# A change to a kernel

A Trainium2 kernel in raw Bass. Each change is traced through the code before it is run; then its result is given, and at the end why.

## The inputs

The reference program's inputs, by name, type and shape:

~~~text
x: float32 [128, 128, 512]
adj: float32 [128, 128]
L0_gnn_Wq: float32 [512, 512]
L0_gnn_bq: float32 [512]
L0_gnn_Wk: float32 [512, 512]
L0_gnn_bk: float32 [512]
L0_gnn_Wv: float32 [512, 512]
L0_gnn_bv: float32 [512]
L0_gnn_Wo: float32 [512, 512]
L0_gnn_bo: float32 [512]
L1_gnn_Wq: float32 [512, 512]
L1_gnn_bq: float32 [512]
L1_gnn_Wk: float32 [512, 512]
L1_gnn_bk: float32 [512]
L1_gnn_Wv: float32 [512, 512]
L1_gnn_bv: float32 [512]
~~~

## The kernel

This version passes the check below. Parts that the changes do not touch are left out, as marked.

~~~python
from contextlib import ExitStack
import concourse.bass as bass
from concourse import mybir
F32 = mybir.dt.float32
F32R = mybir.dt.float32r
ALU = mybir.AluOpType
ACT = mybir.ActivationFunctionType
P = 128
NODES = 128
D = 512
H = 8
HD = D // H
HB = 4
HALVES = H // HB
NC = D // P
GB = 2
T = GB * NODES
SCALE = 1.0 / 8.0
EPS = 1e-5
SQ = 32
BLK = P // SQ
MASKED = -1000000000.0
BIG = 3.0e38
WEIGHTS = ["q0", "k0", "v0", "o0", "q1", "k1", "v1"]
N_STAGE = 6
DVE_W = 2
FIRST_W = 6
assert HD * 2 == P and NC * 2 == H and HB == NC
def adj_resnorm_kernel(nc, x_tok, x_feat, adj, wts, biases, out):
    G = x_feat.shape[0]
    def live(group):
        return not isinstance(group, int) or 0 <= group < G
    with ExitStack() as ctx:
        def sb(name, shape, dt=F32):
            return ctx.enter_context(nc.sbuf_tensor(name, shape, dt))
        def ps(name, shape):
            return ctx.enter_context(nc.psum_tensor(name, shape, F32))
        def sem(name):
            return ctx.enter_context(nc.semaphore(name))
# ... lines 40 to 48 left out
        x_res = sb("x_res", [P, GB, D])
# ... lines 50 to 54 left out
        at_hi = sb("at_hi", [P, NC, NODES], F32R)
        at_lo = sb("at_lo", [P, NC, NODES], F32R)
# ... lines 57 to 80 left out
        ps_proj = [ps(f"ps_proj{i}", [P, 512]) for i in range(2)]
# ... lines 82 to 117 left out
        blocks_set = [sem(f"blocks_set{l}") for l in range(2)]
        probt_in = [sem(f"probt_in{l}") for l in range(2)]
        att_done = [sem(f"att_done{l}") for l in range(2)]
        at_hi_set = sem("at_hi_set")
        at_lo_set = sem("at_lo_set")
        wo_done = sem("wo_done")
        at1_set = sem("at1_set")
        back_done = sem("back_done")
        sum_set = [sem(f"sum_set{l}") for l in range(2)]
        stats_set = [sem(f"stats_set{l}") for l in range(2)]
        mean_set = [sem(f"mean_set{l}") for l in range(2)]
        eps_set = [sem(f"eps_set{l}") for l in range(2)]
        rstd_set = [sem(f"rstd_set{l}") for l in range(2)]
        ln_set = [sem(f"ln_set{l}") for l in range(2)]
        x1_blocks_set = sem("x1_blocks_set")
        x1t_in = sem("x1t_in")
        x1_hi_set = sem("x1_hi_set")
        x1_lo_set = sem("x1_lo_set")
        x1_res_set = sem("x1_res_set")
        def need(eng, semaphore, value):
            if not isinstance(value, int) or value > 0:
                eng.wait_ge(semaphore, value)
        def steps(eng, phase_a, phase_b, last_steps, between=None):
            for g in range(3):
                phase_a(g)
                if g == 0 and between:
                    between()
                phase_b(g)
            with eng.Fori(3, G) as g:
                phase_a(g)
                phase_b(g)
            last_steps()
        def emptied(g, u):
            def of_layer(l, group, i):
                if i < 4:
                    return (q_lo_set if i < 2 else k_raw_set)[l], group * 2 + i % 2 + 1
                return v_set[l], group * 2 + i - 3
            if u < 6:
                return live(g) and of_layer(0, g, u)
            if u in (11, 13):
                return live(g) and (sum_set[0], g * 2 + (u - 11) // 2 + 1)
            return live(g - 1) and of_layer(1, g - 1, 5 if u == 12 else u - 6)
        def need_bank(eng, g, u):
            for back in range(2, 14, 2):
                s, n = (g, u - back) if u >= back else (g - 1, u - back + 14)
                if isinstance(s, int) and s < 0:
                    return
                last = emptied(s, n)
                if last:
                    eng.wait_ge(*last)
                    return
        def k_block(part, i, e):
            return part[e * HD:(e + 1) * HD, :, 2 * i:2 * i + 2, e, :]
        def k_source(e):
            return k_raw[e * HD:(e + 1) * HD].rearrange("p c (b n) -> p b c n", b=GB)
        def x1_part(part, b):
            return part[1][:, :, b * NODES:(b + 1) * NODES].rearrange("p c (n t) -> p c n t", n=BLK)
        block = ctx.enter_context(nc.Block())
        @block.sync
        def _(sp):
            sp.dma_start(xt_raw, x_feat[0]).then_inc(raw_in, 16)
            halves = [(n, half) for n in WEIGHTS for half in range(2)]
            for i, (n, half) in enumerate(halves):
                if i >= N_STAGE:
                    sp.wait_ge(w_hi_set, i - N_STAGE + 1)
                    sp.wait_ge(w_lo_set, i - N_STAGE + 1)
                sp.dma_start(stage[i % N_STAGE].rearrange("p (c n) -> p c n", c=2),
                             wts[n].rearrange("(c p) n -> p c n", p=P)[:, 2 * half:2 * half + 2, :]
                             ).then_inc(staged[i % N_STAGE], 16)
                if i == FIRST_W + 1:
                    sp.dma_start(x_res[:], x_tok[0]).then_inc(x_in, 16)
            def phase_a(g):
                if live(g - 2):
                    carry_blocks(1, g - 2, 0)
                if live(g - 1):
                    carry_x1(g - 1, 1)
                if live(g) and not (isinstance(g, int) and g == 0):
                    need(sp, ln_set[0], g * 2)
                    sp.dma_start(x_res[:], x_tok[g]).then_inc(x_in, 16)
                if live(g - 2):
                    carry_blocks(1, g - 2, 1)
                    store(g - 2, 0)
            def carry_blocks(l, group, b):
                if l == 0 and live(group - 2):
                    sp.wait_ge(att_done[1], (group - 2) * 2 + b + 1)
                elif l == 1 and live(group + 1):
                    sp.wait_ge(att_done[0], (group + 1) * 2 + b + 1)
                else:
                    need(sp, att_done[l], group * 2 + b - 1)
                sp.sem_inc(sp_passed, 1)
                m = group + 1 if l == 1 else group - 1
                if b == 1 and live(m) and (l == 1 or not live(group - 2)):
                    sp.wait_ge(x1_hi_set, m * 2 + 1)
                    sp.sem_inc(sp_passed, 1)
                    sp.wait_ge(x1_lo_set, m * 2 + 1)
                    sp.sem_inc(sp_passed, 1)
                sp.wait_ge(blocks_set[l], group * 4 + 2 * b + 2)
                for n in range(BLK):
                    sp.dma_start(prob_t[b][:, n].rearrange("p e c q -> p (e c q)"),
                                 blocks_t[n * SQ:(n + 1) * SQ].rearrange("p n e c q -> p n (e c q)")
                                 ).then_inc(probt_in[l], 16)
            def carry_x1(m, b):
                if b == 0:
                    sp.wait_ge(att_done[0], m * 2 + 2)
                    sp.sem_inc(sp_passed, 1)
                sp.wait_ge(x1_blocks_set, m * 2 + b + 1)
                for n in range(BLK):
                    sp.dma_start(x1_turned[b][:, n].rearrange("p c t -> p (c t)"),
                                 x1_blocks[b][n * SQ:(n + 1) * SQ].rearrange("p (n k) -> p n k", n=BLK)
                                 ).then_inc(x1t_in, 16)
            def load_raw(g):
                need(sp, x0_hi_set, g)
                need(sp, x0_lo_set, g)
                sp.sem_inc(sp_passed, 1)
                if live(g - 2):
                    sp.wait_ge(x1_hi_set, (g - 1) * 2)
                    sp.sem_inc(sp_passed, 1)
                    sp.wait_ge(x1_lo_set, (g - 1) * 2)
                    sp.sem_inc(sp_passed, 1)
                if live(g - 3):
                    for b in range(GB):
                        sp.wait_ge(y_out[b], (g - 2) * 16)
                        sp.sem_inc(sp_passed, 1)
                sp.dma_start(xt_raw, x_feat[g]).then_inc(raw_in, 16)
            def store(j, b):
                sp.wait_ge(ln_set[1], j * 2 + b + 1)
                sp.dma_start(out[j, b], y[:, b, :]).then_inc(y_out[b], 16)
            def phase_b(g):
                y_unused = not live(g - 2)
                if y_unused and live(g + 1):
                    load_raw(g + 1)
                if live(g):
                    carry_blocks(0, g, 0)
                    carry_blocks(0, g, 1)
                if live(g - 2):
                    store(g - 2, 1)
                if not y_unused and live(g + 1):
                    load_raw(g + 1)
                if live(g):
                    carry_x1(g, 0)
            def last_steps():
                carry_x1(G - 1, 1)
                carry_blocks(1, G - 2, 0)
                carry_blocks(1, G - 2, 1)
                store(G - 2, 0)
                carry_blocks(1, G - 1, 0)
                store(G - 2, 1)
                carry_blocks(1, G - 1, 1)
                store(G - 1, 0)
                store(G - 1, 1)
            for g in range(3):
# ... lines 269 to 279 left out
        def _(pe):
            def project_t(l, ps_out, w, chunks, done):
                for i, m in enumerate(chunks):
                    cols = slice(m * P, m * P + P)
                    for c in range(NC):
                        parts = [(w_hi[w], xt_hi[l]), (w_hi[w], xt_lo[l]), (w_lo[w], xt_hi[l])]
                        for n, (wp, xp) in enumerate(parts):
                            last = pe.matmul(ps_out[:, i * T:(i + 1) * T], wp[:, c, cols], xp[:, c, :],
                                             start=(c == 0 and n == 0), stop=(c == NC - 1 and n == 2))
                last.then_inc(done, 1)
            def project(ps_out, hi, lo, w, done):
                for c in range(NC):
                    parts = [(hi(c), w_hi[w]), (hi(c), w_lo[w]), (lo(c), w_hi[w])]
                    for n, (xp, wp) in enumerate(parts):
                        last = pe.matmul(ps_out[:, :], xp, wp[:, c, :],
                                         start=(c == 0 and n == 0), stop=(c == NC - 1 and n == 2))
                last.then_inc(done, 1)
            def unit(l, g, u, group, i):
                need_bank(pe, g, u)
                bank = ps_proj[u % 2]
                if i < 4:
                    project_t(l, bank, ("q" if i < 2 else "k") + str(l), (2 * (i % 2), 2 * (i % 2) + 1), qk_done[l])
                else:
                    tok = slice((i - 4) * NODES, (i - 3) * NODES)
                    project(bank, lambda c: xt_hi[l][:, c, tok], lambda c: xt_lo[l][:, c, tok], f"v{l}", v_done[l])
            def scores(l, group, b, banks_free, count):
                pe.wait_ge(q_lo_set[l], group * 2 + 2)
                pe.wait_ge(k_lo_even_set[l], group * 2 + 2)
                pe.wait_ge(k_lo_odd_set[l], group * 2 + 2)
                tok = slice(b * NODES, (b + 1) * NODES)
                for i in range(HALVES):
                    need(pe, banks_free, count + 2 * b + i + 1)
                    for c in (2 * i, 2 * i + 1):
                        ps_pair = ps_score[b][i][:, 2 * (c % 2):2 * (c % 2) + 2, :]
                        parts = [(q_hi, k_hi), (q_hi, k_lo), (q_lo, k_hi)]
                        for n, (qp, kp) in enumerate(parts):
                            last = pe.matmul(ps_pair, qp[:, c, tok], kp[:, b, c], start=(n == 0), stop=(n == 2))
                    last.then_inc(score_done[l], 1)
            def attend(l, group, b):
                pe.wait_ge(probt_in[l], (group * 2 + b + 1) * 16 * BLK)
                pe.wait_ge(v_set[l], group * 2 + b + 1)
                for c in range(NC):
                    for e in range(2):
                        h = 2 * c + e
                        last = pe.matmul(ps_att[e * HD:(e + 1) * HD, c * NODES:(c + 1) * NODES],
                                         v[l][b][:, h * HD:(h + 1) * HD], prob_t[b][:, :, h // HB, h % HB, :],
                                         start=True, stop=True)
                last.then_inc(att_done[l], 1)
            def transpose_back(j, b):
                pe.wait_ge(at1_set, j * 2 + b + 1)
                need(pe, sum_set[1], j * 2 + b)
                for c in range(NC):
                    last = pe.transpose(ps_turn[:, c, :], at1[b][:, c * NODES:(c + 1) * NODES], ident[:])
                last.then_inc(back_done, 1)
            def phase_a(g):
                j, m = g - 2, g - 1
                att, proj = live(j), live(g)
                def layer0_unit(i):
                    if proj:
                        if i == 0:
                            pe.wait_ge(x0_hi_set, g + 1)
                            pe.wait_ge(x0_lo_set, g + 1)
                        if isinstance(g, int) and g == 0 and i % 2 == 0:
                            pe.wait_ge(w_hi_set, i + 2)
                            pe.wait_ge(w_lo_set, i + 2)
                        unit(0, g, i, g, i)
                if att:
                    free = (masked_set[0], m * 4) if live(m) else (masked_set[1], j * 4 - 4)
                    scores(1, j, 0, *free)
                    scores(1, j, 1, *free)
                layer0_unit(0)
                layer0_unit(1)
                layer0_unit(2)
                layer0_unit(3)
                if att:
                    if live(m):
                        need(pe, at_hi_set, g * 2)
                        need(pe, at_lo_set, g * 2)
                    else:
                        need(pe, at1_set, j * 2)
                    attend(1, j, 0)
                layer0_unit(4)
                if att:
                    transpose_back(j, 0)
                layer0_unit(5)
                if att:
                    pe.wait_ge(at1_set, j * 2 + 1)
                    attend(1, j, 1)
            def phase_b(g):
                j, m = g - 2, g - 1
                att, proj = live(g), live(m)
                def layer1_unit(i):
                    if proj:
                        if i == 0:
                            pe.wait_ge(x1_hi_set, m * 2 + 2)
                            pe.wait_ge(x1_lo_set, m * 2 + 2)
                        if isinstance(g, int) and g == 1 and i == 0:
                            pe.wait_ge(w_hi_set, 2 * len(WEIGHTS))
                            pe.wait_ge(w_lo_set, 2 * len(WEIGHTS))
                        unit(1, g, (6, 7, 8, 9, 10, 12)[i], m, i)
                def wo(b):
                    pe.wait_ge(at_hi_set, g * 2 + b + 1)
                    pe.wait_ge(at_lo_set, g * 2 + b + 1)
                    u = 11 + 2 * b
                    need_bank(pe, g, u)
                    project(ps_proj[u % 2], lambda c: at_hi[:, c, :], lambda c: at_lo[:, c, :], "o0", wo_done)
                if att:
                    free = (masked_set[1], j * 4) if live(j) else (masked_set[0], g * 4 - 4)
                    scores(0, g, 0, *free)
                if live(j):
                    transpose_back(j, 1)
                if att:
                    scores(0, g, 1, *free)
                layer1_unit(0)
                layer1_unit(1)
                layer1_unit(2)
                layer1_unit(3)
                if att:
                    if isinstance(g, int) and g == 0:
                        pe.wait_ge(bo_set, 1)
                    if live(j):
                        pe.wait_ge(at1_set, j * 2 + 2)
                    else:
                        need(pe, at_hi_set, g * 2)
                        need(pe, at_lo_set, g * 2)
                    attend(0, g, 0)
                layer1_unit(4)
                if att:
                    wo(0)
                    attend(0, g, 1)
                layer1_unit(5)
                if att:
                    wo(1)
            def last_steps():
                j, m = G - 2, G - 1
                def layer1_unit(i):
                    unit(1, G, (6, 7, 8, 9, 10, 12)[i], m, i)
                scores(1, j, 0, masked_set[0], m * 4)
                scores(1, j, 1, masked_set[0], m * 4)
                pe.wait_ge(x1_hi_set, m * 2 + 2)
                pe.wait_ge(x1_lo_set, m * 2 + 2)
                layer1_unit(0)
                layer1_unit(1)
                layer1_unit(2)
                pe.wait_ge(at_hi_set, G * 2)
                pe.wait_ge(at_lo_set, G * 2)
                attend(1, j, 0)
                layer1_unit(3)
                transpose_back(j, 0)
                attend(1, j, 1)
                layer1_unit(4)
                transpose_back(j, 1)
                scores(1, m, 0, masked_set[1], m * 4 - 4)
                scores(1, m, 1, masked_set[1], m * 4 - 4)
                layer1_unit(5)
                for b in range(GB):
                    pe.wait_ge(at1_set, m * 2 + b)
                    attend(1, m, b)
                    transpose_back(m, b)
            def bias_product():
                pe.wait_ge(ident_set, 2)
                pe.wait_ge(bv_split, 2)
                pe.wait_ge(w_hi_set, FIRST_W + 2)
                pe.wait_ge(w_lo_set, FIRST_W + 2)
                project(ps_att, lambda c: at_hi[:, c, :], lambda c: at_lo[:, c, :], "o0", bv_wo_done)
            steps(pe, phase_a, phase_b, last_steps, bias_product)
        @block.scalar
        def _(act):
# ... lines 448 to 456 left out
            def weight_high(i):
                n, half = halves[i]
                act.wait_ge(staged[i % N_STAGE], 16 * (i // N_STAGE + 1))
                act.wait_ge(w_hi_set, i)
                act.activation(w_hi[n][:, 2 * half:2 * half + 2, :].rearrange("p c n -> p (c n)"),
                               stage[i % N_STAGE], ACT.Copy).then_inc(w_hi_set, 1)
# ... lines 463 to 465 left out
            def zero_k():
                act.wait_ge(zeros_set, 1)
                for part in (k_hi, k_lo):
                    for b in range(GB):
                        act.activation(part[:, b].rearrange("p c e n -> p (c e n)"), x1[:].rearrange("p b n -> p (b n)"),
                                       ACT.Copy).then_inc(zeros_set, 1)
            def qk_out(l, u, group, i, taken_by, times, split_by, halves_split):
# ... lines 473 to 478 left out
                for n in range(2):
                    m = 2 * (i % 2) + n
                    src = ps_proj[u % 2][:, n * T:(n + 1) * T]
                    if i < 2:
                        dst = q_hi[:, m, :]
                    else:
                        dst = k_raw[:, n, :].rearrange("p (b j n) -> p b n j", b=GB, n=SQ)
                        src = src.rearrange("p (b n j) -> p b n j", b=GB, j=BLK)
                    bias = (bq_col if i < 2 else bk_col)[l]
                    last = act.activation(dst, src, ACT.Identity, bias=bias[:, m:m + 1])
                last.then_inc((q_hi_set if i < 2 else k_raw_set)[l], 1)
            def v_out(l, u, group, b, used_by, times):
                act.wait_ge(v_done[l], group * 2 + b + 1)
                need(act, att_done[used_by], times)
                act.activation(v[l][b][:], ps_proj[u % 2][:, :], ACT.Copy).then_inc(v_set[l], 1)
            def exps(l, group, b, i):
                act.wait_ge(masked_set[l], group * 4 + 2 * b + i + 1)
                for n in range(HB):
                    last = act.activation(prob[b][:, i, n, :], prob[b][:, i, n, :], ACT.Exp,
                                          bias=neg_max[l][b][:, i, n:n + 1], scale=-1.0,
                                          accum_out=row_sum[l][b][:, i, n:n + 1])
                last.then_inc(exp_set[l], 1)
            def x1_high(m, b):
                act.wait_ge(x1t_in, (m * 2 + b + 1) * 16 * BLK)
                need(act, qk_done[1], m * 4)
                need(act, v_done[1], m * 2)
                act.activation(x1_part(xt_hi, b), x1_turned[b].rearrange("p n c t -> p c n t"), ACT.Copy
                               ).then_inc(x1_hi_set, 1)
            def at1_copy(j, b):
                act.wait_ge(att_done[1], j * 2 + b + 1)
                act.wait_ge(blocks_set[1], j * 4 + 2 * b + 2)
                act.activation(at1[b], ps_att[:], ACT.Copy).then_inc(at1_set, 1)
            def phase_a(g):
                j, m = g - 2, g - 1
                att, proj, xt = live(j), live(g), live(m)
                def q_or_k(i):
                    if proj:
                        l, last = (1, j) if att else (0, g - 1)
                        qk_out(0, i, g, i, l, last * 4 + 4,
                               *((0, g * 2 + 1) if i == 3 else (l, last * 2 + 2)))
                def at1_out(b):
                    if att:
                        at1_copy(j, b)
                def more_weights(i):
                    if isinstance(g, int) and g == 0:
                        weight_high(FIRST_W + 2 * i)
                        weight_high(FIRST_W + 2 * i + 1)
                if att:
                    exps(1, j, 0, 0)
                    exps(1, j, 0, 1)
                q_or_k(0)
                if xt:
                    x1_high(m, 0)
                if isinstance(g, int) and g == 0:
                    zero_k()
                if att:
                    exps(1, j, 1, 0)
                q_or_k(1)
                if att:
                    exps(1, j, 1, 1)
                more_weights(0)
                q_or_k(2)
                more_weights(1)
                q_or_k(3)
                more_weights(2)
                more_weights(3)
                at1_out(0)
                if xt:
                    x1_high(m, 1)
                if proj:
                    v_out(0, 4, g, 0, *((1, j * 2 + 1) if att else (0, g * 2 - 1)))
                    v_out(0, 5, g, 1, 0, g * 2)
            def phase_b(g):
                j, m = g - 2, g - 1
                att, proj = live(g), live(m)
                def q_or_k(i):
                    if proj:
                        l, last = (0, g) if att else (1, m - 1)
                        qk_out(1, 6 + i, m, i, l, last * 4 + 4,
                               *((1, m * 2 + 1) if i == 3 else (l, last * 2 + 2)))
                def at_high(b):
                    if att:
                        act.wait_ge(att_done[0], g * 2 + b + 1)
                        need(act, wo_done, g * 2 + b)
                        act.activation(at_hi[:].rearrange("p c n -> p (c n)"), ps_att[:], ACT.Copy
                                       ).then_inc(at_hi_set, 1)
                if live(j):
                    at1_copy(j, 1)
# ... lines 567 to 571 left out
                    exps(0, g, 1, 0)
                q_or_k(1)
                if att:
                    exps(0, g, 1, 1)
                q_or_k(2)
                q_or_k(3)
                at_high(0)
                if proj:
                    v_out(1, 10, m, 0, *((0, g * 2 + 1) if att else (1, m * 2 - 1)))
                at_high(1)
                if proj:
                    v_out(1, 12, m, 1, 1, m * 2)
            def last_steps():
                j, m = G - 2, G - 1
                x1_high(m, 0)
                exps(1, j, 0, 0)
                exps(1, j, 0, 1)
                x1_high(m, 1)
                exps(1, j, 1, 0)
                qk_out(1, 6, m, 0, 1, j * 4 + 4, 1, j * 2 + 2)
                exps(1, j, 1, 1)
                qk_out(1, 7, m, 1, 1, j * 4 + 4, 1, j * 2 + 2)
                qk_out(1, 8, m, 2, 1, j * 4 + 4, 0, m * 2 + 2)
                at1_copy(j, 0)
                qk_out(1, 9, m, 3, 1, j * 4 + 4, 1, m * 2 + 1)
                at1_copy(j, 1)
                v_out(1, 10, m, 0, 1, m * 2 - 1)
                exps(1, m, 0, 0)
                exps(1, m, 0, 1)
                v_out(1, 12, m, 1, 1, m * 2)
                exps(1, m, 1, 0)
                exps(1, m, 1, 1)
                at1_copy(m, 0)
                at1_copy(m, 1)
            steps(act, phase_a, phase_b, last_steps)
        @block.vector
        def _(dve):
            halves = [(n, half) for n in WEIGHTS for half in range(2)]
            def weight_low(i):
                n, half = halves[i]
                hi = w_hi[n][:, 2 * half:2 * half + 2, :].rearrange("p c n -> p (c n)")
                if i < DVE_W:
                    dve.wait_ge(staged[i % N_STAGE], 16 * (i // N_STAGE + 1))
                    dve.tensor_copy(hi, stage[i % N_STAGE]).then_inc(w_hi_set, 1)
                dve.wait_ge(w_hi_set, i + 1)
                dve.tensor_tensor(w_lo[n][:, 2 * half:2 * half + 2, :].rearrange("p c n -> p (c n)"),
                                  stage[i % N_STAGE], hi.bitcast(F32), ALU.subtract).then_inc(w_lo_set, 1)
            def x0_high(group):
                need(dve, qk_done[0], group * 4)
                need(dve, v_done[0], group * 2)
                dve.wait_ge(raw_in, (group + 1) * 16)
                dve.tensor_copy(xt_hi[0][:], xt_raw).then_inc(x0_hi_set, 1)
# ... lines 624 to 627 left out
            def constants():
                dve.tensor_scalar(mask[0][:], mask[0][:], -1.0, 1.0, ALU.mult, ALU.add).then_inc(mask_step, 1)
                dve.wait_ge(mask_step, 1)
                dve.tensor_scalar(mask[0][:], mask[0][:], MASKED / SCALE, None, ALU.mult).then_inc(mask_step, 1)
                dve.tensor_scalar(mask[1][:], mask[1][:], 0.0, MASKED / SCALE, ALU.is_equal, ALU.mult).then_inc(mask_step, 1)
                dve.wait_ge(mask_step, 3)
                dve.tensor_copy(at_hi[:], bv0_col[:].unsqueeze(2).to_broadcast([P, NC, NODES])).then_inc(bv_split, 1)
                dve.wait_ge(bv_split, 1)
                dve.tensor_tensor(at_lo[:], bv0_col[:].unsqueeze(2).to_broadcast([P, NC, NODES]),
                                  at_hi[:].bitcast(F32), ALU.subtract).then_inc(bv_split, 1)
                dve.wait_ge(zeros_set, 1 + 2 * GB)
            def mask_scores(l, group, b, halves=range(HALVES)):
                if 0 in halves:
                    if l == 0 and live(group - 2):
                        need(dve, back_done, (group - 2) * 2 + b + 1)
                    elif l == 1 and live(group + 1):
                        need(dve, blocks_set[0], (group + 1) * 4 + 2 * b + 2)
                    else:
                        need(dve, blocks_set[l], group * 4 + 2 * b - 2)
                        if l == 1:
                            need(dve, back_done, group * 2 + b - 1)
                for i in halves:
                    dve.wait_ge(score_done[l], group * 4 + 2 * b + i + 1)
                    dve.sem_inc(dve_passed, 1)
                    for n in range(HB):
                        last = dve.tensor_tensor_reduce(prob[b][:, i, n, :], ps_score[b][i][:, n, :], mask[l][:],
                                                        -SCALE, BIG, ALU.add, ALU.min,
                                                        neg_max[l][b][:, i, n:n + 1])
                    last.then_inc(masked_set[l], 1)
            def invert_sums(l, group, b):
                for i in range(HALVES):
                    dve.wait_ge(exp_set[l], group * 4 + 2 * b + i + 1)
                    dve.reciprocal(inv_sum[l][b][:, i, :], row_sum[l][b][:, i, :]).then_inc(inv_set[l], 1)
            def q_low(l, u, group, i):
                dve.wait_ge(q_hi_set[l], group * 2 + i + 1)
                for n in range(2):
                    m = 2 * i + n
                    last = dve.scalar_tensor_tensor(q_lo[:, m, :], ps_proj[u % 2][:, n * T:(n + 1) * T],
                                                    bq_col[l][:, m:m + 1], q_hi[:, m, :].bitcast(F32),
                                                    ALU.add, ALU.subtract)
                last.then_inc(q_lo_set[l], 1)
            def k_split(l, group, i):
                dve.wait_ge(k_raw_set[l], group * 2 + i + 1)
                for e in range(2):
                    hi, raw = k_block(k_hi, i, e), k_source(e)
                    dve.tensor_copy(hi, raw).then_inc(k_hi_set[l], 1)
                dve.wait_ge(k_hi_set[l], group * 4 + 2 * i + 2)
                dve.tensor_tensor(k_block(k_lo, i, 1), raw, hi.bitcast(F32), ALU.subtract).then_inc(k_lo_odd_set[l], 1)
            def statistics(l, group, b):
                done = group * 2 + b + 1
                row = (x_res if l == 0 else y)[:, b, :]
                dve.wait_ge(sum_set[l], done)
                dve.bn_stats(stats[l][:, b, :], row).then_inc(stats_set[l], 1)
                dve.wait_ge(stats_set[l], done)
                dve.sem_inc(dve_passed, 1)
                dve.bn_aggr(mean_var[l][:, b, :], stats[l][:, b, :]).then_inc(mean_set[l], 1)
                dve.wait_ge(mean_set[l], done)
                dve.tensor_scalar(var_eps[l][:, b:b + 1], mean_var[l][:, b, 1:2], EPS, None, ALU.add
                                  ).then_inc(eps_set[l], 1)
            def normalise(l, group, b):
                done = group * 2 + b + 1
                dve.wait_ge(rstd_set[l], done)
                if l == 0:
                    need(dve, x1_blocks_set, done - 2)
                    need(dve, x1_res_set, done - 2)
                src, dst = (x_res, x1) if l == 0 else (y, y)
                dve.tensor_scalar(dst[:, b, :], src[:, b, :], mean_var[l][:, b, 0:1], rstd[l][:, b:b + 1],
                                  ALU.subtract, ALU.mult).then_inc(ln_set[l], 1)
            def transpose_blocks(l, group, b, carried, times):
                need(dve, carried, times)
                if l == 1 and b == 0 and live(group + 1):
                    dve.wait_ge(x1t_in, ((group + 1) * 2 + 1) * 16 * BLK)
                for i in range(HALVES):
                    dve.wait_ge(norm_set[l], group * 4 + 2 * b + i + 1)
                    dve.transpose(blocks_t[:, :, i].rearrange("p n h q -> p h n q"),
                                  prob[b][:, i].rearrange("p h (n k) -> p h n k", k=SQ)).then_inc(blocks_set[l], 1)
            def transpose_x1(m, b):
                if b == 0:
                    dve.wait_ge(probt_in[0], (m + 1) * 2 * 16 * BLK)
                else:
                    dve.wait_ge(x0_lo_set, m + 2 if live(m + 1) else G)
                    if live(m - 2):
                        for graph in range(GB):
                            dve.wait_ge(y_out[graph], (m - 1) * 16)
                dve.wait_ge(ln_set[0], m * 2 + b + 1)
                dve.transpose(x1_blocks[b], x1[:, b, :]).then_inc(x1_blocks_set, 1)
            def x1_low(m, b):
                dve.wait_ge(x1_hi_set, m * 2 + b + 1)
                dve.tensor_tensor(x1_part(xt_lo, b), x1_turned[b].rearrange("p n c t -> p c n t"),
                                  x1_part(xt_hi, b).bitcast(F32), ALU.subtract).then_inc(x1_lo_set, 1)
            def residual1(j, b):
                dve.wait_ge(back_done, j * 2 + b + 1)
                dve.wait_ge(x0_lo_set, j + 3 if live(j + 2) else G)
                x1_graphs = j * 2 + 4 if live(j + 1) else G * 2
                dve.wait_ge(x1t_in, x1_graphs * 16 * BLK)
                dve.wait_ge(x1_lo_set, x1_graphs)
                if not isinstance(j, int) or j > 0:
                    dve.wait_ge(y_out[b], j * 16)
                dve.wait_ge(x1_res_set, j * 2 + b + 1)
                dve.tensor_tensor(y[:, b, :], ps_turn[:].rearrange("p c n -> p (c n)"), x1_res[:, b, :], ALU.add).then_inc(sum_set[1], 1)
            def at_low(g, b):
                dve.wait_ge(at_hi_set, g * 2 + b + 1)
                dve.tensor_tensor(at_lo[:].rearrange("p c n -> p (c n)"), ps_att[:],
                                  at_hi[:].rearrange("p c n -> p (c n)").bitcast(F32), ALU.subtract
                                  ).then_inc(at_lo_set, 1)
            def residual0(g, b):
                dve.wait_ge(wo_done, g * 2 + b + 1)
                dve.wait_ge(x_res_set, g + 1)
                dve.tensor_tensor(x_res[:, b, :], ps_proj[1][:, :], x_res[:, b, :], ALU.add).then_inc(sum_set[0], 1)
            def phase_a(g):
                j, m = g - 2, g - 1
                per = 2 * 16 * BLK
                def more_weights(i):
                    if isinstance(g, int) and g == 0:
                        weight_low(FIRST_W + 2 * i)
                        weight_low(FIRST_W + 2 * i + 1)
                if live(j):
                    mask_scores(1, j, 0)
                if live(m):
                    residual0(m, 1)
                    statistics(0, m, 1)
                if live(j):
                    invert_sums(1, j, 0)
                    mask_scores(1, j, 1, (0,))
                if live(g):
                    q_low(0, 0, g, 0)
                if live(j):
                    mask_scores(1, j, 1, (1,))
                if isinstance(g, int) and g == 0:
                    constants()
                if live(j):
                    transpose_blocks(1, j, 0, *((probt_in[0], g * per) if live(m) else (probt_in[1], j * per)))
                if live(g):
                    q_low(0, 1, g, 1)
                if live(m):
                    normalise(0, m, 1)
                    transpose_x1(m, 1)
                    x1_low(m, 0)
                more_weights(0)
                if live(j):
                    invert_sums(1, j, 1)
                if live(g):
                    k_split(0, g, 0)
                more_weights(1)
                if live(j):
                    transpose_blocks(1, j, 1, probt_in[1], j * per + per // 2)
                if live(g):
                    k_split(0, g, 1)
                more_weights(2)
                more_weights(3)
                if live(m):
                    x1_low(m, 1)
                if live(j):
                    residual1(j, 0)
                    statistics(1, j, 0)
                    normalise(1, j, 0)
            def phase_b(g):
                j, m = g - 2, g - 1
# ... lines 786 to 797 left out
                if att:
                    invert_sums(0, g, 1)
                if live(m):
                    k_split(1, m, 0)
                if att:
                    transpose_blocks(0, g, 1, probt_in[0], g * per + per // 2)
                if live(j):
                    residual1(j, 1)
                    statistics(1, j, 1)
                if att:
                    at_low(g, 0)
                if live(j):
                    normalise(1, j, 1)
                if live(m):
                    k_split(1, m, 1)
                if att:
                    residual0(g, 0)
                    statistics(0, g, 0)
                    at_low(g, 1)
                    normalise(0, g, 0)
                    transpose_x1(g, 0)
                    if not isinstance(g, int) or g + 1 < G:
                        x0_high(g + 1)
            def last_steps():
                j, m = G - 2, G - 1
                per = 2 * 16 * BLK
                mask_scores(1, j, 0)
                residual0(m, 1)
                statistics(0, m, 1)
                x1_low(m, 0)
                normalise(0, m, 1)
                transpose_x1(m, 1)
                mask_scores(1, j, 1)
                invert_sums(1, j, 0)
                x1_low(m, 1)
                transpose_blocks(1, j, 0, probt_in[0], G * per)
                q_low(1, 6, m, 0)
                invert_sums(1, j, 1)
                q_low(1, 7, m, 1)
                transpose_blocks(1, j, 1, probt_in[1], j * per + per // 2)
                k_split(1, m, 0)
                k_split(1, m, 1)
                residual1(j, 0)
                statistics(1, j, 0)
                normalise(1, j, 0)
                mask_scores(1, m, 0)
                mask_scores(1, m, 1)
                residual1(j, 1)
                statistics(1, j, 1)
                invert_sums(1, m, 0)
                normalise(1, j, 1)
                transpose_blocks(1, m, 0, probt_in[1], m * per)
                invert_sums(1, m, 1)
                transpose_blocks(1, m, 1, probt_in[1], m * per + per // 2)
                for b in range(GB):
                    residual1(m, b)
                    statistics(1, m, b)
                    normalise(1, m, b)
            def add_bias_product():
                dve.wait_ge(w_lo_set, 2 * len(WEIGHTS))
                dve.wait_ge(bv_wo_done, 1)
                dve.tensor_tensor(bo_row[:], ps_att[:], bo_row[:], ALU.add).then_inc(bo_set, 1)
            for g in range(3):
                phase_a(g)
# ... lines 862 to 871 left out
        def _(pool):
# ... lines 873 to 877 left out
            def x0_low(group):
                pool.wait_ge(x0_hi_set, group + 1)
                pool.tensor_tensor(xt_lo[0][:], xt_raw, xt_hi[0][:].bitcast(F32), ALU.subtract
                                   ).then_inc(x0_lo_set, 1)
            def inverse_deviation(l, group, b):
                done = group * 2 + b + 1
                pool.wait_ge(eps_set[l], done)
                need(pool, ln_set[l], done - 2)
                pool.tensor_tensor(rstd[l][:, b:b + 1], var_eps[l][:, b:b + 1], minus_half[:], ALU.pow
                                   ).then_inc(rstd_set[l], 1)
            def normalise_probs(l, group, b):
                for i in range(HALVES):
                    pool.wait_ge(inv_set[l], group * 4 + 2 * b + i + 1)
                    pool.tensor_tensor(prob[b][:, i], prob[b][:, i],
                                       inv_sum[l][b][:, i, :].unsqueeze(2).to_broadcast([P, HB, NODES]), ALU.mult
                                       ).then_inc(norm_set[l], 1)
            def k_low_even(l, group, i):
                pool.wait_ge(k_hi_set[l], group * 4 + 2 * i + 1)
                pool.tensor_tensor(k_block(k_lo, i, 0), k_source(0), k_block(k_hi, i, 0).bitcast(F32), ALU.subtract
                                   ).then_inc(k_lo_even_set[l], 1)
            def copy_x1(m, b):
                pool.wait_ge(ln_set[0], m * 2 + b + 1)
                need(pool, sum_set[1], m * 2 + b - 1)
                pool.tensor_tensor(x1_res[:, b, :], x1[:, b, :], bv1_row[:], ALU.add).then_inc(x1_res_set, 1)
            def phase_a(g):
                j, m = g - 2, g - 1
                if live(m):
                    inverse_deviation(0, m, 1)
                if live(j):
                    normalise_probs(1, j, 0)
                if live(j):
                    normalise_probs(1, j, 1)
                if live(g):
                    k_low_even(0, g, 0)
                    k_low_even(0, g, 1)
                    pool.wait_ge(x_in, (g + 1) * 16)
                    if isinstance(g, int) and g == 0:
                        pool.wait_ge(bo_set, 1)
                    pool.tensor_tensor(x_res[:], x_res[:], bo_row[:].unsqueeze(1).to_broadcast([P, GB, D]), ALU.add
                                       ).then_inc(x_res_set, 1)
                if live(j):
                    inverse_deviation(1, j, 0)
            def phase_b(g):
                j, m = g - 2, g - 1
                if live(g):
                    normalise_probs(0, g, 0)
                    normalise_probs(0, g, 1)
                if live(m):
                    k_low_even(1, m, 0)
# ... lines 927 to 936 left out
            def last_steps():
                j, m = G - 2, G - 1
                inverse_deviation(0, m, 1)
                normalise_probs(1, j, 0)
                normalise_probs(1, j, 1)
                k_low_even(1, m, 0)
                k_low_even(1, m, 1)
                inverse_deviation(1, j, 0)
                copy_x1(m, 0)
                inverse_deviation(1, j, 1)
                normalise_probs(1, m, 0)
                normalise_probs(1, m, 1)
                copy_x1(m, 1)
                inverse_deviation(1, m, 0)
                inverse_deviation(1, m, 1)
# ... lines 952 to 963 left out
def kernel(**inputs):
# ... lines 965 to 987 left out
    aps = {n: nc.dram_tensor(n, a.shape, mybir.dt.from_np(a.dtype), kind="ExternalInput").ap()
           for n, a in arrays.items()}
    out = nc.dram_tensor("out", (groups, GB, NODES, D), F32, kind="ExternalOutput").ap()
# ... lines 991 to 995 left out
~~~

## The check

Each version is built for the chip and then run in the instruction-level simulator with its race detector on. The run must end, and the outputs must be finite and agree with the reference within bounds. A version can fail by a data race, a semaphore race, a deadlock, NaN or inf, wrong values, a read of memory that it has not written, or a refusal by the build. The simulator fills memory that was never written with NaN and refuses most reads of bytes that still belong to an earlier tile.

## Change 1, to the kernel above

~~~diff
--- before.py
+++ after.py
@@ -130,7 +130,7 @@
         rstd_set = [sem(f"rstd_set{l}") for l in range(2)]
         ln_set = [sem(f"ln_set{l}") for l in range(2)]
         x1_blocks_set = sem("x1_blocks_set")
-        x1t_in = sem("x1t_in")
+        x1t_in = [sem(f"x1t_in{b}") for b in range(GB)]
         x1_hi_set = sem("x1_hi_set")
         x1_lo_set = sem("x1_lo_set")
         x1_res_set = sem("x1_res_set")
@@ -154,9 +154,9 @@
                 return v_set[l], group * 2 + i - 3
             if u < 6:
                 return live(g) and of_layer(0, g, u)
-            if u in (11, 13):
-                return live(g) and (sum_set[0], g * 2 + (u - 11) // 2 + 1)
-            return live(g - 1) and of_layer(1, g - 1, 5 if u == 12 else u - 6)
+            if u >= 12:
+                return live(g) and (sum_set[0], g * 2 + u - 11)
+            return live(g - 1) and of_layer(1, g - 1, u - 6)
         def need_bank(eng, g, u):
             for back in range(2, 14, 2):
                 s, n = (g, u - back) if u >= back else (g - 1, u - back + 14)
@@ -187,6 +187,8 @@
                 if i == FIRST_W + 1:
                     sp.dma_start(x_res[:], x_tok[0]).then_inc(x_in, 16)
             def phase_a(g):
+                if live(g - 1):
+                    carry_x1(g - 1, 0)
                 if live(g - 2):
                     carry_blocks(1, g - 2, 0)
                 if live(g - 1):
@@ -224,7 +226,7 @@
                 for n in range(BLK):
                     sp.dma_start(x1_turned[b][:, n].rearrange("p c t -> p (c t)"),
                                  x1_blocks[b][n * SQ:(n + 1) * SQ].rearrange("p (n k) -> p n k", n=BLK)
-                                 ).then_inc(x1t_in, 16)
+                                 ).then_inc(x1t_in[b], 16)
             def load_raw(g):
                 need(sp, x0_hi_set, g)
                 need(sp, x0_lo_set, g)
@@ -253,9 +255,8 @@
                     store(g - 2, 1)
                 if not y_unused and live(g + 1):
                     load_raw(g + 1)
-                if live(g):
-                    carry_x1(g, 0)
             def last_steps():
+                carry_x1(G - 1, 0)
                 carry_x1(G - 1, 1)
                 carry_blocks(1, G - 2, 0)
                 carry_blocks(1, G - 2, 1)
@@ -325,6 +326,11 @@
                                          v[l][b][:, h * HD:(h + 1) * HD], prob_t[b][:, :, h // HB, h % HB, :],
                                          start=True, stop=True)
                 last.then_inc(att_done[l], 1)
+            def wo(group, b):
+                pe.wait_ge(at_hi_set, group * 2 + b + 1)
+                pe.wait_ge(at_lo_set, group * 2 + b + 1)
+                need_bank(pe, group, 12 + b)
+                project(ps_proj[b], lambda c: at_hi[:, c, :], lambda c: at_lo[:, c, :], "o0", wo_done)
             def transpose_back(j, b):
                 pe.wait_ge(at1_set, j * 2 + b + 1)
                 need(pe, sum_set[1], j * 2 + b)
@@ -347,6 +353,8 @@
                     free = (masked_set[0], m * 4) if live(m) else (masked_set[1], j * 4 - 4)
                     scores(1, j, 0, *free)
                     scores(1, j, 1, *free)
+                if live(m):
+                    wo(m, 1)
                 layer0_unit(0)
                 layer0_unit(1)
                 layer0_unit(2)
@@ -376,13 +384,7 @@
                         if isinstance(g, int) and g == 1 and i == 0:
                             pe.wait_ge(w_hi_set, 2 * len(WEIGHTS))
                             pe.wait_ge(w_lo_set, 2 * len(WEIGHTS))
-                        unit(1, g, (6, 7, 8, 9, 10, 12)[i], m, i)
-                def wo(b):
-                    pe.wait_ge(at_hi_set, g * 2 + b + 1)
-                    pe.wait_ge(at_lo_set, g * 2 + b + 1)
-                    u = 11 + 2 * b
-                    need_bank(pe, g, u)
-                    project(ps_proj[u % 2], lambda c: at_hi[:, c, :], lambda c: at_lo[:, c, :], "o0", wo_done)
+                        unit(1, g, 6 + i, m, i)
                 if att:
                     free = (masked_set[1], j * 4) if live(j) else (masked_set[0], g * 4 - 4)
                     scores(0, g, 0, *free)
@@ -394,6 +396,7 @@
                 layer1_unit(1)
                 layer1_unit(2)
                 layer1_unit(3)
+                layer1_unit(4)
                 if att:
                     if isinstance(g, int) and g == 0:
                         pe.wait_ge(bo_set, 1)
@@ -403,19 +406,17 @@
                         need(pe, at_hi_set, g * 2)
                         need(pe, at_lo_set, g * 2)
                     attend(0, g, 0)
-                layer1_unit(4)
-                if att:
-                    wo(0)
+                layer1_unit(5)
+                if att:
+                    wo(g, 0)
                     attend(0, g, 1)
-                layer1_unit(5)
-                if att:
-                    wo(1)
             def last_steps():
                 j, m = G - 2, G - 1
                 def layer1_unit(i):
-                    unit(1, G, (6, 7, 8, 9, 10, 12)[i], m, i)
+                    unit(1, G, 6 + i, m, i)
                 scores(1, j, 0, masked_set[0], m * 4)
                 scores(1, j, 1, masked_set[0], m * 4)
+                wo(m, 1)
                 pe.wait_ge(x1_hi_set, m * 2 + 2)
                 pe.wait_ge(x1_lo_set, m * 2 + 2)
                 layer1_unit(0)
@@ -499,7 +500,7 @@
                                           accum_out=row_sum[l][b][:, i, n:n + 1])
                 last.then_inc(exp_set[l], 1)
             def x1_high(m, b):
-                act.wait_ge(x1t_in, (m * 2 + b + 1) * 16 * BLK)
+                act.wait_ge(x1t_in[b], (m + 1) * 16 * BLK)
                 need(act, qk_done[1], m * 4)
                 need(act, v_done[1], m * 2)
                 act.activation(x1_part(xt_hi, b), x1_turned[b].rearrange("p n c t -> p c n t"), ACT.Copy
@@ -578,9 +579,8 @@
                 at_high(0)
                 if proj:
                     v_out(1, 10, m, 0, *((0, g * 2 + 1) if att else (1, m * 2 - 1)))
+                    v_out(1, 11, m, 1, 1, m * 2)
                 at_high(1)
-                if proj:
-                    v_out(1, 12, m, 1, 1, m * 2)
             def last_steps():
                 j, m = G - 2, G - 1
                 x1_high(m, 0)
@@ -598,7 +598,7 @@
                 v_out(1, 10, m, 0, 1, m * 2 - 1)
                 exps(1, m, 0, 0)
                 exps(1, m, 0, 1)
-                v_out(1, 12, m, 1, 1, m * 2)
+                v_out(1, 11, m, 1, 1, m * 2)
                 exps(1, m, 1, 0)
                 exps(1, m, 1, 1)
                 at1_copy(m, 0)
@@ -696,7 +696,7 @@
             def transpose_blocks(l, group, b, carried, times):
                 need(dve, carried, times)
                 if l == 1 and b == 0 and live(group + 1):
-                    dve.wait_ge(x1t_in, ((group + 1) * 2 + 1) * 16 * BLK)
+                    dve.wait_ge(x1t_in[0], (group + 2) * 16 * BLK)
                 for i in range(HALVES):
                     dve.wait_ge(norm_set[l], group * 4 + 2 * b + i + 1)
                     dve.transpose(blocks_t[:, :, i].rearrange("p n h q -> p h n q"),
@@ -718,9 +718,8 @@
             def residual1(j, b):
                 dve.wait_ge(back_done, j * 2 + b + 1)
                 dve.wait_ge(x0_lo_set, j + 3 if live(j + 2) else G)
-                x1_graphs = j * 2 + 4 if live(j + 1) else G * 2
-                dve.wait_ge(x1t_in, x1_graphs * 16 * BLK)
-                dve.wait_ge(x1_lo_set, x1_graphs)
+                dve.wait_ge(x1t_in[1], (j + 2 if live(j + 1) else G) * 16 * BLK)
+                dve.wait_ge(x1_lo_set, j * 2 + 4 if live(j + 1) else G * 2)
                 if not isinstance(j, int) or j > 0:
                     dve.wait_ge(y_out[b], j * 16)
                 dve.wait_ge(x1_res_set, j * 2 + b + 1)
@@ -733,7 +732,7 @@
             def residual0(g, b):
                 dve.wait_ge(wo_done, g * 2 + b + 1)
                 dve.wait_ge(x_res_set, g + 1)
-                dve.tensor_tensor(x_res[:, b, :], ps_proj[1][:, :], x_res[:, b, :], ALU.add).then_inc(sum_set[0], 1)
+                dve.tensor_tensor(x_res[:, b, :], ps_proj[b][:, :], x_res[:, b, :], ALU.add).then_inc(sum_set[0], 1)
             def phase_a(g):
                 j, m = g - 2, g - 1
                 per = 2 * 16 * BLK
@@ -742,26 +741,33 @@
                         weight_low(FIRST_W + 2 * i)
                         weight_low(FIRST_W + 2 * i + 1)
                 if live(j):
-                    mask_scores(1, j, 0)
+                    mask_scores(1, j, 0, (0,))
+                if live(m):
+                    at_low(m, 1)
+                if live(j):
+                    mask_scores(1, j, 0, (1,))
+                if live(m):
+                    normalise(0, m, 0)
+                    transpose_x1(m, 0)
+                if live(j):
+                    mask_scores(1, j, 1, (0,))
+                    invert_sums(1, j, 0)
+                    mask_scores(1, j, 1, (1,))
                 if live(m):
                     residual0(m, 1)
                     statistics(0, m, 1)
                 if live(j):
-                    invert_sums(1, j, 0)
-                    mask_scores(1, j, 1, (0,))
+                    transpose_blocks(1, j, 0, *((probt_in[0], g * per) if live(m) else (probt_in[1], j * per)))
                 if live(g):
                     q_low(0, 0, g, 0)
-                if live(j):
-                    mask_scores(1, j, 1, (1,))
                 if isinstance(g, int) and g == 0:
                     constants()
-                if live(j):
-                    transpose_blocks(1, j, 0, *((probt_in[0], g * per) if live(m) else (probt_in[1], j * per)))
+                if live(m):
+                    normalise(0, m, 1)
+                    transpose_x1(m, 1)
                 if live(g):
                     q_low(0, 1, g, 1)
                 if live(m):
-                    normalise(0, m, 1)
-                    transpose_x1(m, 1)
                     x1_low(m, 0)
                 more_weights(0)
                 if live(j):
@@ -813,22 +819,23 @@
                 if att:
                     residual0(g, 0)
                     statistics(0, g, 0)
-                    at_low(g, 1)
-                    normalise(0, g, 0)
-                    transpose_x1(g, 0)
                     if not isinstance(g, int) or g + 1 < G:
                         x0_high(g + 1)
             def last_steps():
                 j, m = G - 2, G - 1
                 per = 2 * 16 * BLK
-                mask_scores(1, j, 0)
+                mask_scores(1, j, 0, (0,))
+                at_low(m, 1)
+                mask_scores(1, j, 0, (1,))
+                normalise(0, m, 0)
+                transpose_x1(m, 0)
+                mask_scores(1, j, 1)
                 residual0(m, 1)
                 statistics(0, m, 1)
-                x1_low(m, 0)
+                invert_sums(1, j, 0)
                 normalise(0, m, 1)
                 transpose_x1(m, 1)
-                mask_scores(1, j, 1)
-                invert_sums(1, j, 0)
+                x1_low(m, 0)
                 x1_low(m, 1)
                 transpose_blocks(1, j, 0, probt_in[0], G * per)
                 q_low(1, 6, m, 0)
@@ -901,10 +908,10 @@
                 pool.tensor_tensor(x1_res[:, b, :], x1[:, b, :], bv1_row[:], ALU.add).then_inc(x1_res_set, 1)
             def phase_a(g):
                 j, m = g - 2, g - 1
+                if live(j):
+                    normalise_probs(1, j, 0)
                 if live(m):
                     inverse_deviation(0, m, 1)
-                if live(j):
-                    normalise_probs(1, j, 0)
                 if live(j):
                     normalise_probs(1, j, 1)
                 if live(g):
~~~

### Trace

1. Hunks, in order.
 - `x1t_in` becomes two semaphores, one per graph.
 - `emptied` renumbers: units 6..11 are layer 1, 12 and 13 are the two output projections.
 - SP: `carry_x1(.,0)` moves from the end of `phase_b(g)` to the head of `phase_a(g+1)`, and to `last_steps`.
 - PE: `wo` is shared and writes `ps_proj[b]`; `wo(m,1)` moves into the next `phase_a`; layer-1 units 4 and 5 shift around `attend(0,g,0)`.
 - ACT: `x1_high` uses the new semaphores; `v_out` unit 12 becomes 11 (bank 1) and goes ahead of `at_high(1)`.
 - DVE: waits on `x1t_in` are rewritten; `residual0` reads `ps_proj[b]`; `at_low(.,1)`, `normalise(0,.,0)`, `transpose_x1(.,0)` move to the next `phase_a`; `last_steps` is reordered.
 - Pool: `normalise_probs(1,j,0)` goes before `inverse_deviation(0,m,1)`.

2. Banks of `ps_proj`. PE issues 0..5 in `phase_a(g)`, 6..11 then 12 in `phase_b(g)`, 13 in `phase_a(g+1)`, then 0 of g+1. Parity alternates and 12/13 map to banks 0/1, matching `ps_proj[b]`. `emptied(g,12)` gives `sum_set[0]` at 2g+1, 13 gives 2g+2, the counts of `residual0(g,0)` and `(g,1)`.
 Middle trip: `need_bank(g,12)` looks at 10, `v_set[1]` 2(g-1)+1; 13 looks at 11, 2(g-1)+2; unit 0 of g+1 looks at (g,12), unit 1 at (g,13).
 First trip: `need_bank(0,12)` skips 10, 8, 6 (group -1) and finds 4, `v_set[0]` 1; 13 finds 5, value 2.
 End: `need_bank(G,6)` skips 4, 2, 0 and meets (G-1,12), 2G-1; 7 meets 2G; 8 meets `q_lo_set[1]`; 11 meets 9, `k_raw_set[1]` 2m+2. Every write waits for the previous reader of its bank, so between a write and the reader before it the PSUM collision rule of the Trainium skill's page "PSUM — Partial Sum Buffer" is kept.

3. Does delaying `at_low(m,1)` let `ps_att`, `at_hi` or `at_lo` be overwritten? `attend(1,j,0)` waits `at_hi_set` and `at_lo_set` at 2g = 2m+2, so `ps_att` is read out first. For g=1 there is no j; `attend(0,1,0)` waits the same two at 2. `at_high(0)` of g needs `wo_done` 2g, which includes `wo(m,1)`; `at_low(g,0)` follows `at_hi_set` 2g+1. In `last_steps`, `attend(1,j,0)` has both waits at 2G. No buffer is exposed.

4. Could `phase_a(g)` form a cycle? PE: scores(1,j,0), scores(1,j,1), `wo(m,1)`. The scores want `masked_set[0]` up to 4m+4, finished in `phase_b(m)`. `wo(m,1)` wants `at_lo_set` 2m+2; DVE reaches it after one masked half, whose scores PE has already issued. `at_high(1)` is the last ACT item of `phase_b(m)`, needing `wo_done` 2m+1 from `wo(m,0)`. DVE then does masks, `normalise(0,m,0)`, `transpose_x1(m,0)`, masks, `invert_sums(1,j,0)` (ACT's first two exps), and `residual0(m,1)`, releasing unit 1. Unit 0 needed only 2m+1. The chain runs forward.

5. ACT in the same trip: exps of graph 0, `q_or_k(0)` (unit 0), `x1_high(m,0)`. The last waits `x1t_in[0]` at (m+1)*64, supplied by SP's first item, which needs `x1_blocks_set` 2m+1 from DVE step 4. `exps(1,j,1,0)` and `q_or_k(1)` then go; unit 1 is free. DVE's `transpose_blocks(1,j,0)` waits Pool's `normalise_probs(1,j,0)`, now first on Pool, and `inverse_deviation(0,m,1)` follows it, ahead of `normalise(0,m,1)`. `q_low(0,0)` comes after with nothing behind it blocking.

6. The x1 transfer buffers. The guards suggest `x1_blocks[0]` shares bytes with `blocks_t` and `x1_turned[0]` with `prob_t[1]`; the declarations are left out. `transpose_x1(m,0)` waits `probt_in[0]` at (m+1)*128, so both layer-0 carries of m have read `blocks_t`. The next writer, `transpose_blocks(1,j,0)`, waits `x1t_in[0]` at (j+2)*64 = (m+1)*64. For g=1 no layer-1 transpose occurs; DVE's `x1_low(0,0)` waits `x1_hi_set`, which follows `x1t_in[0]`, before `phase_b(1)`. `carry_x1(m,0)` waits `att_done[0]` 2m+2, and `carry_blocks(1,j,1)` waits `x1_hi_set` and `x1_lo_set` 2m+1; `carry_blocks(0,1,1)` has that wait at 1. Moving SP's call later does not pass any of these.

7. Counts on the split semaphore: four DMAs of 16 per graph give 64 each group. `x1_high` waits (m+1)*64; `residual1` waits `x1t_in[1]` at (j+2)*64, or G*64 at the end, and `x1_lo_set` at 2j+4, or 2G. Each waits for the full total, as the Trainium skill's page "DMA: Bandwidth & Descriptors" requires. The next group's carry needs a later DVE transpose, behind those waits.

8. `phase_b(g)`: unit 10 before `attend(0,g,0)` needs `k_raw_set[1]` 2m+1 from `q_or_k(2)`, and that ACT item precedes `at_high(0)`. Unit 11 needs `q_or_k(3)`, whose visible argument asks for the split of block 0; DVE does `k_split(1,m,0)` without the attention result. `wo(g,0)` needs `v_out(1,10)`, after `at_high(0)`; `v_out(1,11)` needs unit 11, ahead of `wo`. No item waits on a later one. Part of `qk_out` and DVE's and Pool's `phase_b` are left out, so those waits are taken only as printed.

9. `x0_high(g+1)` now precedes `normalise(0,g,0)`. It needs `raw_in`, from `load_raw(g+1)`, which needs `store(g-2,1)`, whose `normalise(1,j,1)` is earlier on DVE. x1 readers: `normalise(0,m,0)` waits `x1_blocks_set` and `x1_res_set` at 2m-1, the previous group's. Reload of `x_res` waits `ln_set[0]` 2g, after both normalises. `mean_var` reuse: `transpose_x1` waits `ln_set[0]`, so DVE has seen the read complete before the next `bn_aggr`.

10. `last_steps`: ACT starts with `x1_high(m,0)`; DVE reaches `transpose_x1(m,0)` using masks and `at_low(m,1)` only, and SP starts with that carry. Pool's `inverse_deviation(0,m,1)` is first there, fed by `statistics(0,m,1)` after `wo(m,1)`. SP does both x1 carries before block carries, and DVE writes `x1_blocks[1]` before `transpose_blocks(1,j,0)`. `x1_high(m,1)` follows two exps already masked. PE's unit 6 then has its x1 parts; `v_out(1,11)` reads bank 1, where unit 11 writes.

11. Weighing: no fault emerged. The riskiest new access is the delayed DVE read of `ps_att` in `at_low(m,1)`, closed by `need(pe, at_lo_set, g * 2)` before `attend(1, j, 0)`. Next is `blocks_t` reuse, closed by `dve.wait_ge(x1t_in[0], (group + 2) * 16 * BLK)`. Remaining doubt lies in the unprinted lines. The forecast is a pass.

Verdict before the run: it passes the check (chance of passing: 86 in 100).

### Result

The version passed the check.

## Why change 1 passed

A near version failed with a semaphore race:

~~~text
SemaphoreRace: SP (I-108) increments semaphore 177:x1t_in from 64 to 80 and is not ordered after Activation (I-2251)'s wait for it >= 64, which can be met by SP (I-103) (incremented it to 16), SP (I-104) (incremented it to 32), SP (I-105) (incremented it to 48), SP (I-106) (incremented it to 64) and also by SP (I-104) (incremented it to 32), SP (I-105) (incremented it to 48), SP (I-106) (incremented it to 64) and this update: on hardware the wait may pass after either.
~~~

From that version to this one:

~~~diff
--- before.py
+++ after.py
@@ -131,5 +131,5 @@
         ln_set = [sem(f"ln_set{l}") for l in range(2)]
         x1_blocks_set = sem("x1_blocks_set")
-        x1t_in = sem("x1t_in")
+        x1t_in = [sem(f"x1t_in{b}") for b in range(GB)]
         x1_hi_set = sem("x1_hi_set")
         x1_lo_set = sem("x1_lo_set")
@@ -227,5 +227,5 @@
                     sp.dma_start(x1_turned[b][:, n].rearrange("p c t -> p (c t)"),
                                  x1_blocks[b][n * SQ:(n + 1) * SQ].rearrange("p (n k) -> p n k", n=BLK)
-                                 ).then_inc(x1t_in, 16)
+                                 ).then_inc(x1t_in[b], 16)
             def load_raw(g):
                 need(sp, x0_hi_set, g)
@@ -501,5 +501,5 @@
                 last.then_inc(exp_set[l], 1)
             def x1_high(m, b):
-                act.wait_ge(x1t_in, (m * 2 + b + 1) * 16 * BLK)
+                act.wait_ge(x1t_in[b], (m + 1) * 16 * BLK)
                 need(act, qk_done[1], m * 4)
                 need(act, v_done[1], m * 2)
@@ -697,5 +697,5 @@
                 need(dve, carried, times)
                 if l == 1 and b == 0 and live(group + 1):
-                    dve.wait_ge(x1t_in, ((group + 1) * 2 + 1) * 16 * BLK)
+                    dve.wait_ge(x1t_in[0], (group + 2) * 16 * BLK)
                 for i in range(HALVES):
                     dve.wait_ge(norm_set[l], group * 4 + 2 * b + i + 1)
@@ -719,7 +719,6 @@
                 dve.wait_ge(back_done, j * 2 + b + 1)
                 dve.wait_ge(x0_lo_set, j + 3 if live(j + 2) else G)
-                x1_graphs = j * 2 + 4 if live(j + 1) else G * 2
-                dve.wait_ge(x1t_in, x1_graphs * 16 * BLK)
-                dve.wait_ge(x1_lo_set, x1_graphs)
+                dve.wait_ge(x1t_in[1], (j + 2 if live(j + 1) else G) * 16 * BLK)
+                dve.wait_ge(x1_lo_set, j * 2 + 4 if live(j + 1) else G * 2)
                 if not isinstance(j, int) or j > 0:
                     dve.wait_ge(y_out[b], j * 16)
@@ -910,8 +909,8 @@
             def phase_a(g):
                 j, m = g - 2, g - 1
+                if live(j):
+                    normalise_probs(1, j, 0)
                 if live(m):
                     inverse_deviation(0, m, 1)
-                if live(j):
-                    normalise_probs(1, j, 0)
                 if live(j):
                     normalise_probs(1, j, 1)
~~~

The easiest place to break is SP's pair of calls, adjacent at group 1: `carry_x1(g - 1, 0)`, then `carry_x1(g - 1, 1)`. Each issues four DMAs of 16, and ACT's `x1_high(0, 0)` waits for 64.

In the passing kernel, both graphs shared `x1t_in`, but graph 1's carry was held back. DVE ran `q_low(0, 1, g, 1)` before `transpose_x1(m, 1)`. `q_low` waits for `q_hi_set[0]` from ACT's `q_or_k(1)`, which follows `x1_high(m, 0)`. In `last_steps`, `x1_low(m, 0)` did the same job. This change moves `transpose_x1(m, 1)` ahead of both.

The near version kept one semaphore. Its message names I-103 to I-106, graph 0's four DMAs, and I-108, likely graph 1's first. The increments of I-104, I-105, I-106 and I-108 also total 64, so ACT could pass with I-103 unfinished.

Here `.then_inc(x1t_in[b], 16)` and `act.wait_ge(x1t_in[b], (m + 1) * 16 * BLK)` count each graph alone. The next group's increments follow `x1_low(m, b)`, which waits for ACT's `x1_hi_set`.

The message reports the race, and the DMA page of the Trainium skill states the rule that removes it: one semaphore per in-flight slot, not one per stream.

On a chip. No chip run of this version is shown, and a pass in the simulator leaves that open.

The trace in hindsight. The forecast was right. Step 7 decided it: 4 × 16 = 64 per graph, and the next group's carry lies behind the waits. Step 10 says that DVE reaches `transpose_x1(m, 0)` by masks and `at_low(m, 1)` only; `normalise(0, m, 0)`, which waits for Pool's `rstd_set[0]`, stands before it too. Step 7 treats the split as a recount, though. No step noticed that moving `transpose_x1(m, 1)` ahead of `q_low(0, 1, g, 1)` removed the order that a shared `x1t_in` relied on, and step 11 ranks `at_low(m,1)` as riskiest instead. Step 6 took the sharing of `blocks_t` and `prob_t[1]` from guards, since the declarations are left out; step 8 rested partly on left-out `phase_b` and `qk_out` lines. The pass settles these doubts for the simulator only.

To carry over. When reordering lets a second group of DMAs start before the first group's consumer has waited, check whether both groups count on one semaphore, and find which cross-engine wait used to separate them.
